# A change to a kernel

A Trainium2 kernel in raw Bass. Each change is traced through the code before it is run; then its result is given, and at the end why.

## The inputs

From the reference program:

~~~python
kernel_name = 'mk_gnn_preln_d2_gnn_r32_62fa8a'
~~~

The reference program's inputs, by name, type and shape:

~~~text
x: float32 [1250, 128]
src: int32 [20000]
dst: int32 [20000]
edge_attr_4: float32 [20000, 4]
L0_gnn_W: float32 [128, 128]
L0_gnn_b_W: float32 [128]
L0_gnn_a_src: float32 [128]
L0_gnn_a_dst: float32 [128]
L0_gnn_a_b: float32 [1]
L0_gnn_res_W: float32 [128, 128]
L0_gnn_res_b: float32 [128]
L0_gnn_Wi: float32 [384, 128]
L0_gnn_Wh_g: float32 [384, 128]
L0_gnn_bi: float32 [384]
L0_gnn_bh: float32 [384]
L1_gnn_W_edge: float32 [4, 128, 128]
L1_gnn_b_edge: float32 [4, 128]
L1_gnn_W_ih: float32 [384, 128]
L1_gnn_W_hh: float32 [384, 128]
L1_gnn_b_ih: float32 [384]
L1_gnn_b_hh: float32 [384]
~~~

## The kernel

This version passes the check below. Parts that the changes do not touch are left out, as marked.

~~~python
from contextlib import ExitStack
from collections import namedtuple
import numpy as np
import concourse.bass as bass
from concourse import mybir
ALU = mybir.AluOpType
ACT = mybir.ActivationFunctionType
AX = mybir.AxisListType
F32 = mybir.dt.float32
F16 = mybir.dt.float16
BF16 = mybir.dt.bfloat16
F8 = mybir.dt.float8e4
I32 = mybir.dt.int32
U16 = mybir.dt.uint16
P = 128
N = 1250
E = 20000
TYPES = 4
STEPS = 4
NT = -(-N // P)
NP = NT * P
LAST = N - (NT - 1) * P
ET = -(-E // P)
EFULL = E // P
EREST = E - EFULL * P
GROUP = 6
LANE_PARTS = 3
SIXTH = 10923
WIN = 64
NW = NP // WIN
ETP = -(-ET // GROUP) * GROUP
assert all((n * SIXTH) >> 16 == n // GROUP for n in range(2 * P))
SLOTS = NW * ETP
CELLS = NT * WIN
HALF = CELLS // 2
CH = 256
NCH = NP // CH
BASE = 16
SPLIT = 4096.0
UNIT = 512.0
LOW_NIBBLES = 0x0F0F
EARLY = 6
# ... lines 43 to 48 stand in the diff
def build(nc, x, src, dst, attr, W, b_W, a_src, a_dst, a_b, res_W, res_b, Wi, Wh_g, bi, bh,
          W_edge, b_edge, W_ih, W_hh, b_ih, b_hh, out):
    with ExitStack() as ctx:
        def sb(name, shape, dt):
            return ctx.enter_context(nc.sbuf_tensor(name, shape, dt))
# ... lines 54 to 57 left out
        def sems(tag, names):
            return namedtuple("Semaphores", names)(*(sem(tag + n) for n in names.split()))
        ident = sb("ident", [P, P], F32)
        diff = sb("diff", [P, P], F32)
        ones = sb("ones", [P, P], F32)
        iota = sb("iota", [P, CELLS], F16)
# ... lines 64 to 68 left out
        pick = sb("pick", [P, TYPES, TYPES], F16)
# ... lines 70 to 75 stand in the diff
        def carve(shape, dt, size):
            lo, n = used[0], size * int(np.prod(shape))
# ... lines 78 to 98 left out
        aS = carve([2, CH], F32, 4)
# ... lines 100 to 115 left out
        table = sb("table", [1, 3, NW], I32)
        fields = sb("fields", [P, 3, ETP], F32)
# ... lines 118 to 129 stand in the diff
            "p (a i n b) -> p a i n b", a=2, i=NT, b=2)
# ... lines 131 to 158 stand in the diff
        var_e = sb("var_e", [P, NT], F32)
# ... lines 160 to 167 stand in the diff
            "p (u l) -> p u l", u=GROUP)
        total = sb("total", [P, 2], F32)
        verdict = sb("verdict", [1, 2], F32)
        general = sb("general", [1, 1], I32)
        wn = sb("wn", [P, NWT, P], F32)
        wT = sb("wT", [P, NWT, P], F32)
        brow = sb("brow", [NB, P], F32)
        bcol = sb("bcol", [P, NB], F32)
# ... lines 176 to 178 left out
        big = ps("big", [P, 4, 512])
        small = ps("small", [P, 4, 512])
        psA, psB, psC, psD = (small[:, q] for q in range(4))
# ... lines 182 to 193 stand in the diff
        F = sems("f_", "ps out")
        V = sems("v_", "total total_ps verdict general")
        Z = sems("z_", "weights cells slot pair window counts sums kept biased zero nodes nodes_sb taken")
        block = ctx.enter_context(nc.Block())
        def fwin(f):
            return f.rearrange("p (i d) -> p i d", i=NT)
        def there(n):
            return not isinstance(n, int) or 0 <= n < NT
        def later(n, k=1):
            return not isinstance(n, int) or n >= k
# ... lines 204 to 207 left out
        def slow_tile(s, J, t):
            return NT + (s * NT + J) * TYPES + t
# ... lines 210 to 216 stand in the diff
            sp.wait_ge(C.pads, 4)
# ... lines 218 to 239 left out
        def _(pool):
# ... lines 241 to 250 left out
            g.iota(row_down[:], pattern=[[-P, 2]], base=2 * P, channel_multiplier=-1, **kw).then_inc(C.iota, 1)
            g.iota(iota[:], pattern=[[1, CELLS]], base=0, channel_multiplier=0, **kw).then_inc(C.iota, 1)
            g.memset(one_row[:], 1.0).then_inc(C.const, 1)
# ... lines 254 to 261 stand in the diff
                g.memset(pick[:, t, t:t + 1], UNIT).then_inc(C.const, 1)
            def window_cells(j, half):
                if later(j, 2):
# ... lines 265 to 307 stand in the diff
                    last = g.tensor_tensor(cell_w[:, half], fields[:, 2],
                                           base_w[:, bass.ds(2 * J + half, 1)].to_broadcast([P, ETP]), ALU.subtract)
                last.then_inc(Z.cells, 1)
            pool.wait_ge(V.general, 1)
            flag = pool.value_load(general[0:1, 0:1], min_val=0, max_val=1)
# ... lines 313 to 320 stand in the diff
                    with pool.Fori(0, NT) as J:
                        with pool.Fori(0, TYPES) as t:
                            slow_cells(slow_tile(s, J, t), J)
        @block.scalar
        def _(act):
# ... lines 326 to 343 left out
            def layernorm_relu(r, tiles=range(NT)):
                act.wait_ge(S0.norm, r + 1)
                for i in tiles:
                    last = a.activation(hn[:, i], xn[:, i], ACT.Relu, bias=nmr[:, i:i + 1],
                                        scale=rstd[:, i:i + 1])
                last.then_inc(S0.hn, 1)
            def evac(J, half):
                act.wait_ge(K.window, 2 * J + half + 1)
                if J > 0:
                    act.wait_ge(K.digits, J)
                o = packed[:].rearrange("p (i d) -> p i d", i=NT)[:, :, half * WIN:(half + 1) * WIN]
# ... lines 355 to 413 stand in the diff
                       ).then_inc(S0.w_sb, 1)
            act.wait_ge(S0.w_T, 1)
            a.copy(wT[:, 0:2], psD[:, 0:2 * P].rearrange("p (m o) -> p m o", o=P)).then_inc(S0.w_sb, 1)
            a.copy(bcol[:], psD[:, 2 * P:2 * P + NB]).then_inc(S0.bias_sb, 1)
            layernorm_relu(0)
            act.wait_ge(S0.h_T, 1)
            a.copy(hT[:], smallf[:, 0:NP]).then_inc(S0.h_sb, 1)
# ... lines 421 to 459 stand in the diff
                if not first:
# ... lines 461 to 463 left out
                a.activation(hnb[:, q], bank_n[:, CH:2 * CH], ACT.Identity, bias=gb[:, layer, 3:4],
                             scale=0.5).then_inc(G.rz, 1)
            def cell_new(g, q, first=False):
                act.wait_ge(G.vv, g + 1)
# ... lines 468 to 475 stand in the diff
                    cell_new(c, c % 2, c < 2)
            def slow_counts(n):
                act.wait_ge(Z.window, 2 * n + 3)
                o = count32.rearrange("p (i d) -> p i d", i=NT)
                for half in range(2):
                    last = a.copy(o[:, :, half * WIN:(half + 1) * WIN].rearrange("p (b i) d -> p b i d", b=2),
                                  big[:, 2 * half:2 * half + 2, 0:HALF].rearrange("p b (i d) -> p b i d", d=WIN))
                last.then_inc(Z.counts, 1)
# ... lines 484 to 503 stand in the diff
                a.activation(h16[0][:, tiles, 0], hn[:, tiles], ACT.Copy, scale=SPLIT).then_inc(T.init, 1)
            act.wait_ge(X.hT_ps, 1)
# ... lines 506 to 552 left out
        def _(dve):
            v = nc.vector
            n = [0]
            def link(ins):
                n[0] += 1
                ins.then_inc(S0.chain, 1)
# ... lines 559 to 564 stand in the diff
            link(v.tensor_scalar(tmp_i[:, 1], dst_r, WIN - 1, None, ALU.bitwise_and))
# ... lines 566 to 591 left out
            v.scalar_tensor_tensor(fields_r[:, 1], notb[:, 2], float(BASE ** 3 - BASE ** 2), fields_r[:, 1],
                                   ALU.mult, ALU.add).then_inc(S0.rows, 1)
# ... lines 594 to 600 stand in the diff
            link(v.tensor_tensor(rg_f[:, 1], up, rg_f[:, 0], ALU.subtract))
            link(v.tensor_scalar(rg_i[:, 0], rg_f[:, 1], GROUP - 1.0, float(SIXTH), ALU.add, ALU.mult))
# ... lines 603 to 648 left out
            def read_digits(n):
                dve.wait_ge(K.evac, 2 * n + 2)
                pk = packed[:].rearrange("p (i d) -> p i d", i=NT)
                v.tensor_scalar(nibbles[:, 0, :, n * P:(n + 1) * P], pk, LOW_NIBBLES, None, ALU.bitwise_and)
# ... lines 653 to 681 stand in the diff
                v.scalar_tensor_tensor(lmax_col[:], logit_col[:], SLOPE, logit_col[:], ALU.mult,
# ... lines 683 to 733 stand in the diff
                    dve.wait_ge(G.vv, g)
                v.scalar_tensor_tensor(uu, rz[:, q, 0], 1.0, hnb[:, q], ALU.add, ALU.mult).then_inc(G.uu, 1)
# ... lines 736 to 740 left out
            def cell_back(c, g, q):
# ... lines 742 to 745 left out
                v.scalar_tensor_tensor(ee, rz[:, q, 1], 1.0, dd, ALU.add, ALU.mult).then_inc(G.ee, 1)
                dve.wait_ge(G.ee, g + 1)
# ... lines 748 to 773 stand in the diff
                    if c > 1:
                        layer_sum(c - 2)
                cell_back(NCH - 1, NCH - 1, (NCH - 1) % 2)
                layer_sum(NCH - 2)
                layer_sum(NCH - 1)
            def slow_hots(n, kind):
                dve.wait_ge(Z.cells, n + 1)
                dve.sem_inc(Z.taken, 1)
                for half in range(2):
                    with dve.Fori(0, ETP // GROUP) as k:
                        for u in range(GROUP):
# ... lines 785 to 788 left out
                            v.tensor_scalar(lane_slot[:, u], iota[:, 0:P],
                                            fields[:, 0, bass.ds(GROUP * k + u, 1)], None,
                                            ALU.is_equal).then_inc(Z.pair, 1)
            dve.wait_ge(V.general, 1)
# ... lines 793 to 801 stand in the diff
                v.memset(by_type[:, TYPES * ETP:], 1.0).then_inc(Z.weights, 1)
# ... lines 803 to 821 stand in the diff
            last.then_inc(S0.stats, 1)
# ... lines 823 to 886 left out
        def _(pe):
# ... lines 888 to 903 left out
            def spans():
                for lo in range(0, NP, 512):
                    yield lo, min(NP, lo + 512)
# ... lines 907 to 920 left out
            for lo, hi in spans():
                last = mm(smallf[:, lo:hi], wT[:, W_GAT], hT[:, lo:hi], start=True, stop=True)
            last.then_inc(S0.WhT_ps, 1)
# ... lines 924 to 932 stand in the diff
            def window(j, half, tiles_of):
                if later(j, 2):
                    pe.wait_ge(K.evac, j - 1)
                for b in range(2):
                    mm(big[:, 2 * half + b, 0:HALF], zero16[:, 0:P], zero16[:], start=True, stop=False,
                       skip_group_check=True)
                first, tiles, ahead = tiles_of
                with pe.Fori(0, tiles, GROUP) as k:
# ... lines 941 to 943 left out
                    for u in range(0, GROUP, 2):
# ... lines 945 to 951 left out
                        last.then_inc(K.slot, 2)
                for b in range(2):
# ... lines 954 to 1003 stand in the diff
                for m in range(4):
# ... lines 1005 to 1032 stand in the diff
                bank_rz, bank_n = cell_banks(layer, q)
                r, z, nx, nh = bank_rz[:, 0:CH], bank_rz[:, CH:2 * CH], bank_n[:, 0:CH], bank_n[:, CH:2 * CH]
# ... lines 1035 to 1044 left out
                mm(z, wT[:, wx + 1], aS[:, q], start=False, stop=True, **kw).then_inc(G.gates, 1)
# ... lines 1046 to 1075 stand in the diff
                        nodes_turn(c - 2)
                nodes_turn(NCH - 2)
                nodes_turn(NCH - 1)
            def slow_window(n):
                for half in range(2):
                    pe.wait_ge(Z.counts, n + 1)
                    for b in range(2):
                        mm(big[:, 2 * half + b, 0:HALF], zero16[:, 0:P], zero16[:], start=True, stop=False,
                           skip_group_check=True)
                    with pe.Fori(0, ETP // GROUP) as k:
                        for u in range(GROUP):
# ... lines 1087 to 1091 left out
                            last.then_inc(Z.slot, 1)
                    for b in range(2):
# ... lines 1094 to 1121 stand in the diff
            pe.wait_ge(G.vv, NCH)
# ... lines 1123 to 1260 left out
~~~

## The check

Each version is built for the chip and then run in the instruction-level simulator with its race detector on. The run must end, and the outputs must be finite and agree with the reference within bounds. A version can fail by a data race, a semaphore race, a deadlock, NaN or inf, wrong values, a read of memory that it has not written, or a refusal by the build. The simulator fills memory that was never written with NaN and refuses most reads of bytes that still belong to an earlier tile. The race detector takes semaphore waits and drains, with what follows from them, as order. Queue order serves between TensorE's matmuls and transposes, except in the row-tile case below; on another engine it does not order a compute instruction's write after an earlier compute instruction's read, whatever the distance. It also counts as data races, when nothing orders them, two engines on one PSUM bank and 32-partition quadrant, reads included; two matmuls from different row tiles of one tiling mode into one bank and quadrant; and two Pool instructions in which different Q7 cores both read or both write the same 16 partitions, the cores being counted from each operand's start partition. A wait on an engine's compute instruction covers its earlier compute instructions. Most reads of SBUF or PSUM bytes last written under another tensor's name are refused, padding included.

## Change 1, to the kernel above

~~~diff
--- before.py
+++ after.py
@@ -43,6 +43,7 @@
 SLOPE = 0.2
 EPS = 1e-5
 FAR = 1e30
+LOWEST = -1e20
 PAD_DST = 1 << 13
 W_GAT, W_RES, W_GI, W_GH, W_EDGE, W_IH, W_HH, NWT = 0, 1, 2, 5, 8, 12, 15, 18
 B_W, A_SRC, A_DST, B_RES, B_GI, B_GH, B_IH, B_HH, B_EDGE, NB = 0, 1, 2, 3, 4, 7, 10, 13, 16, 20
@@ -70,6 +71,8 @@
         eps = sb("eps", [P, NT], F32)
         power = sb("power", [P, NT], F32)
         few = sb("few", [P, 1], F32)
+        ident16 = sb("ident16", [P, P], F16)
+        a_rows = sb("a_rows", [P, P], F32)
         far = sb("far", [P, 1], F32)
         store = sb("store", [P, ETP * P], BF16)
         used = [0]
@@ -118,12 +121,11 @@
         cell_w = sb("cell_w", [P, 2, ETP], F32)
         cell_hot = sb("cell_hot", [P, GROUP, CELLS], BF16)
         packed = sb("packed", [P, NT * P], U16)
-        wide = sb("wide", [P, 2 * NT * P], F32)
+        wide = sb("wide", [P, NT * P + (TYPES + 1) * ETP], F32)
         pair_sum = sb("pair_sum", [P, NT * P], U16)
-        halves = wide[:, 0:NT * P].bitcast(U16).rearrange("p (u n) -> p u n", u=2)
-        count = sb("count", [P, 3, NT * P], F16)
+        count = sb("count", [P, NT * P], F32)
         count_sum = sb("count_sum", [P, NT], F32)
-        excess = wide[:, NT * P:NT * P + NT * P // 2].bitcast(BF16)
+        excess = sb("excess", [P, NT * P], BF16)
         excess_sum = sb("excess_sum", [P, NT], F32)
         nibbles = sb("nibbles", [P, 2, NT, NP], U16)
         A8 = nibbles[:].rearrange("p a i n -> p (a i n)").bitcast(F8).rearrange(
@@ -131,28 +133,24 @@
         deg = sb("deg", [TYPES, NP], F32)
         absent = sb("absent", [P, NT * P], F32)
         masked = absent
-        top = sb("top", [P, P], F32)
+        s_rows = sb("s_rows", [P, NT * P], F32)
         top_col = sb("top_col", [P, 1], F32)
         logit_col = sb("logit_col", [P, 1], F32)
         lmax_col = sb("lmax_col", [P, 1], F32)
         shift_col = sb("shift_col", [P, 2], F32)
-        diag = sb("diag", [P, 2, P], F32)
         exp_a = sb("exp_a", [P, NT * P], F32)
         exp_b = sb("exp_b", [P, NT * P], F32)
-        denom = sb("denom", [P, P], F32)
-        denom_r = sb("denom_r", [P, P], F32)
-        s_src = sb("s_src", [P, NT], F32)
-        s_neg = sb("s_neg", [P, NT], F32)
-        s_neg2 = sb("s_neg2", [P, NT], F32)
+        denom = sb("denom", [P, 1], F32)
+        denom_r = sb("denom_r", [P, 1], F32)
         s_dst = sb("s_dst", [P, NT], F32)
         ab_col = sb("ab_col", [P, 1], F32)
         xn = sb("xn", [P, NT, P], F32)
         hn = sb("hn", [P, NT, P], F32)
         hT = sb("hT", [P, NP], F32)
         WhT = sb("WhT", [P, NP], F32)
-        Wh = sb("Wh", [P, NT, P], F32)
-        attnT = sb("attnT", [P, NP], F32)
-        prob = WhT
+        Wh = sb("Wh", [P, NT, P + 1], F32)
+        attn = sb("attn", [P, NT, P], F32)
+        probT = WhT
         biasT = WhT
         stats = sb("stats", [P, NT, 6], F32)
         mv = sb("mv", [P, NT, 2], F32)
@@ -160,8 +158,8 @@
         rstd = sb("rstd", [P, NT], F32)
         nmr = sb("nmr", [P, NT], F32)
         count32 = wide[:, 0:NT * P]
-        assert 2 * NT * P >= NT * P + (TYPES + 1) * ETP
         by_type = wide[:, NT * P:NT * P + (TYPES + 1) * ETP]
+        pair_f8 = pair_sum[:].bitcast(F8).rearrange("p (i d b) -> p i d b", i=NT, b=2)
         spare = nibbles[:].rearrange("p a i n -> p (a i n)")
         sums = spare[:, 0:2 * TYPES * NP].bitcast(F32).rearrange("p (t n) -> p t n", t=TYPES)
         lane_slot = spare[:, 2 * TYPES * NP:2 * TYPES * NP + GROUP * P].bitcast(BF16).rearrange(
@@ -182,12 +180,12 @@
         smallf = small[:].rearrange("p b c -> p (b c)")
         bigf = big[:].rearrange("p b c -> p (b c)")
         L = sems("ld_", "attr src dst x w0 w1 w2 w3 w4 w5 w6 bias ab bedge out")
-        C = sems("c_", "iota pads const ident pool0 free")
+        C = sems("c_", "iota pads const ident ident16 pool0 free")
         S0 = sems("s0_", "chain rows ranks ranks_T best best_T table fields_T fields "
                   "w_T w_sb bias_sb hn stats var rstd norm lanes "
-                  "h_T h_sb WhT_ps WhT Wh_T Wh s_ps s_cols bias2_ps bias2")
-        K = sems("k_", "cellw taken pair slot window evac digits psum_ count excess absent masked top topT colmax "
-                 "logit lmax shift diag shiftrow gaps gap exps probs agg denom recip attn conv deg degsb counted")
+                  "h_T h_sb WhT_ps WhT Wh_T Wh a_rows s_ps s_rows s_dst bias2_ps bias2")
+        K = sems("k_", "cellw taken pair slot window evac digits conv countT absent counted excess rowmax logit "
+                 "lmax shift exps larger probs probT probsb agg denom recip attn deg degsb")
         G = sems("g_", "B_ps B_sb a_ps aS gates rz uu vv n dd ee h turn")
         T = sems("t_", "ps hi lo init init_lo")
         X = sems("x_", "ps sum stats hT_ps hT")
@@ -210,7 +208,13 @@
         def slow_edges(n, half, k, u):
             return (n * 2 + half) * ETP + k * GROUP + u
         def cell_banks(layer, q):
-            return (big[:, 2], big[:, 3]) if layer == 0 and q == 0 else (psC, psD)
+            if layer == 1:
+                return psC, psD
+            return ((big[:, 2], big[:, 3]), (psB, psC))[q]
+        def nodes_bank(c):
+            return (psA, psD)[c % 2][:, 0:CH]
+        def degree_bank(n):
+            return big[0:TYPES, 2 + n // 4 % 2]
         @block.sync
         def _(sp):
             rest = EFULL - P
@@ -254,8 +258,9 @@
             g.memset(zero16[:], 0.0).then_inc(C.const, 1)
             g.memset(eps[:], EPS).then_inc(C.const, 1)
             g.memset(power[:], -0.5).then_inc(C.const, 1)
-            g.memset(few[:], 1.0 - TYPES * (BASE - 1)).then_inc(C.const, 1)
+            g.memset(few[:], 1.0 - BASE).then_inc(C.const, 1)
             g.memset(ones[:], 1.0).then_inc(C.const, 1)
+            g.memset(Wh[:, :, P:P + 1], 1.0).then_inc(C.const, 1)
             g.memset(pick[:], 0.0).then_inc(C.pool0, 1)
             pool.wait_ge(C.pool0, 1)
             for t in range(TYPES):
@@ -265,43 +270,15 @@
                     pool.wait_ge(K.window, j - 1)
                 g.tensor_tensor(cell_w[:, half], fields[:, 2],
                                 base_w[:, bass.ds(j, 1)].to_broadcast([P, ETP]), ALU.subtract).then_inc(K.cellw, 1)
-            def probabilities(n, counts):
-                pool.wait_ge(K.exps, n + 1)
-                if later(n):
-                    pool.wait_ge(K.agg, n)
-                g.tensor_tensor(prob[:], exp_a[:], counts, ALU.mult).then_inc(K.probs, 1)
-            def mask_scores(n):
-                pool.wait_ge(K.absent, n + 1)
-                g.tensor_tensor(fwin(masked[:]), s_src[:].unsqueeze(2).to_broadcast([P, NT, P]),
-                                fwin(absent[:]), ALU.subtract).then_inc(K.masked, 1)
             def norm_scale(r):
                 pool.wait_ge(S0.stats, r + 1)
                 g.tensor_tensor(var_e[:], mv[:, :, 1], eps[:], ALU.add).then_inc(S0.var, 1)
                 pool.wait_ge(S0.var, r + 1)
                 g.tensor_tensor(rstd[:], var_e[:], power[:], ALU.pow).then_inc(S0.rstd, 1)
-            def turn(J, r):
-                if there(J):
-                    window_cells(2 * J + 1, 1)
-                if there(J - 2):
-                    mask_scores(J - 2)
-                if there(J + 1):
-                    window_cells(2 * J + 2, 0)
-                if there(J - 3):
-                    probabilities(J - 3, count[:, r])
             norm_scale(0)
             pool.wait_ge(S0.fields, 2)
-            window_cells(0, 0)
-            for J in range(2):
-                turn(J, J)
-            pool.wait_ge(S0.s_cols, 3)
-            for J in range(2, 4):
-                turn(J, J % 3)
-            loops = (NT - 5) // 3
-            with pool.Fori(0, loops) as k:
-                for u in range(3):
-                    turn(3 * k + 4 + u, (1 + u) % 3)
-            for J in range(4 + 3 * loops, NT + 3):
-                turn(J, J % 3)
+            for j in range(NW):
+                window_cells(j, j % 2)
             def slow_cells(n, J):
                 pool.wait_ge(Z.window, 2 * n + 1)
                 for half in range(2):
@@ -313,8 +290,6 @@
             with pool.If(flag):
                 with pool.Fori(0, NT) as J:
                     slow_cells(J, J)
-                    mask_scores(NT + J)
-                    probabilities(NT + J, count32)
             norm_scale(1)
             with pool.If(flag):
                 with pool.Fori(0, STEPS) as s:
@@ -355,59 +330,54 @@
                 a.copy(o.rearrange("p (b i) d -> p b i d", b=2),
                        big[:, 2 * half:2 * half + 2, 0:HALF].rearrange("p b (i d) -> p b i d", d=WIN)
                        ).then_inc(K.evac, 1)
-            def count_all(n):
+            def absences(n):
+                act.wait_ge(K.countT, n + 1)
+                if later(n):
+                    act.wait_ge(K.exps, n)
+                a.activation(absent[:], smallf[:, 0:NP], ACT.Relu, bias=far[:, 0:1], scale=-FAR).then_inc(K.absent, 1)
+            def counts_out(n, total=None):
+                if later(n):
+                    act.wait_ge(K.probs, n)
+                a.activation(count[:], smallf[:, 0:NP], ACT.Copy, accum_out=total).then_inc(K.counted, 1)
+            def excesses(n):
+                act.wait_ge(K.counted, n + 1)
                 if n > 0:
                     act.wait_ge(K.excess, n)
-                a.activation(excess, count[:, n % 3], ACT.Copy,
-                             accum_out=count_sum[:, n:n + 1]).then_inc(K.counted, 1)
-            def absences(n, counts):
-                if later(n):
-                    act.wait_ge(K.top, n)
-                a.activation(absent[:], counts, ACT.Relu, bias=far[:, 0:1], scale=-FAR).then_inc(K.absent, 1)
-            def excesses(n):
-                act.wait_ge(K.counted, n + 1)
-                a.activation(excess, count[:, n % 3], ACT.Relu, bias=few[:, 0:1],
+                a.activation(excess[:], count[:], ACT.Relu, bias=few[:, 0:1],
                              accum_out=excess_sum[:, n:n + 1]).then_inc(K.excess, 1)
-            def diagonals(n):
+            def exponentials(n):
                 act.wait_ge(K.shift, n + 1)
                 if later(n):
-                    act.wait_ge(K.shiftrow, n)
-                a.activation(diag[:, 0], ident[:], ACT.Copy, scale=shift_col[:, 0:1])
-                a.activation(diag[:, 1], ident[:], ACT.Copy, scale=shift_col[:, 1:2]).then_inc(K.diag, 1)
-            def gaps(n):
-                act.wait_ge(K.shiftrow, n + 1)
+                    act.wait_ge(K.probT, n)
+                a.activation(exp_a[:], masked[:], ACT.Exp, bias=shift_col[:, 0:1])
+                a.activation(exp_b[:], masked[:], ACT.Exp, bias=shift_col[:, 1:2], scale=SLOPE).then_inc(K.exps, 1)
+            def probs_out(n):
+                act.wait_ge(K.probT, n + 1)
                 if later(n):
-                    act.wait_ge(K.probs, n)
-                    act.wait_ge(K.gap, n)
-                for i in range(NT):
-                    a.activation(exp_a[:, i * P:(i + 1) * P], psA[:, 0:P], ACT.Relu,
-                                 bias=s_neg[:, i:i + 1], scale=-1.0)
-                    last = a.activation(exp_b[:, i * P:(i + 1) * P], psA[:, P:2 * P], ACT.Relu,
-                                        bias=s_neg2[:, i:i + 1], scale=-1.0)
-                last.then_inc(K.gaps, 1)
-            def exponential(n):
-                act.wait_ge(K.gap, n + 1)
-                a.activation(exp_a[:], exp_a[:], ACT.Exp, scale=-1.0).then_inc(K.exps, 1)
-            def degrees(n):
-                act.wait_ge(K.deg, n + 1)
-                a.copy(deg[:, bass.ts(n, P)], psD[0:TYPES, 0:P]).then_inc(K.degsb, 1)
+                    act.wait_ge(K.agg, n)
+                a.copy(probT[:], smallf[:, 0:NP]).then_inc(K.probsb, 1)
+            def attn_out(n, J):
+                act.wait_ge(K.recip, n + 1)
+                a.activation(attn[:, bass.ds(J, 1)].rearrange("p a d -> p (a d)"), psD[:, 0:P], ACT.Copy,
+                             scale=denom_r[:, 0:1]).then_inc(K.attn, 1)
+            def degrees(lo, hi):
+                act.wait_ge(K.deg, hi)
+                a.copy(deg[:, lo * P:hi * P], degree_bank(lo)[:, 0:(hi - lo) * P]).then_inc(K.degsb, 1)
             def turn(J):
                 if there(J - 1):
                     evac(J - 1, 1)
+                if there(J - 3):
+                    probs_out(J - 3)
+                if there(J - 4):
+                    attn_out(J - 4, J - 4)
                 if there(J - 2):
-                    degrees(J - 2)
-                    act.wait_ge(K.count, J - 1)
-                    absences(J - 2, count[:, (J - 2) % 3])
-                if there(J - 3):
-                    gaps(J - 3)
+                    exponentials(J - 2)
                 if there(J):
                     evac(J, 0)
-                if there(J - 3):
-                    exponential(J - 3)
-                if there(J - 2):
-                    count_all(J - 2)
-                    excesses(J - 2)
-                    diagonals(J - 2)
+                if there(J - 1):
+                    absences(J - 1)
+                    counts_out(J - 1, count_sum[:, J - 1:J])
+                    excesses(J - 1)
             def weights(k):
                 act.wait_ge(S0.w_T, 2 + k)
                 a.copy(wT[:, 2 + 4 * k:6 + 4 * k], big[:, k % 2].rearrange("p (m o) -> p m o", o=P)
@@ -421,39 +391,25 @@
             act.wait_ge(S0.WhT_ps, 1)
             act.wait_ge(S0.bias_sb, 1)
             a.activation(WhT[:], smallf[:, 0:NP], ACT.Identity, bias=bcol[:, B_W:B_W + 1]).then_inc(S0.WhT, 1)
+            act.wait_ge(C.const, 7 + TYPES)
+            a.activation(a_rows[:], ones[:], ACT.Copy, scale=bcol[:, A_SRC:A_SRC + 1]).then_inc(S0.a_rows, 1)
             act.wait_ge(S0.s_ps, 1)
             act.wait_ge(L.ab, 16)
-            sc = psD[:, 0:2 * NT].rearrange("p (i c) -> p i c", c=2)
-            a.activation(s_src[:], sc[:, :, 0], ACT.Copy).then_inc(S0.s_cols, 1)
-            a.activation(s_neg[:], sc[:, :, 0], ACT.Copy, scale=-1.0)
-            a.activation(s_neg2[:], sc[:, :, 0], ACT.Copy, scale=-SLOPE).then_inc(S0.s_cols, 1)
-            a.activation(s_dst[:], sc[:, :, 1], ACT.Identity, bias=ab_col[:, 0:1]).then_inc(S0.s_cols, 1)
+            a.copy(s_rows[:], smallf[:, 0:NP]).then_inc(S0.s_rows, 1)
+            a.activation(s_dst[:], psD[:, 0:NT], ACT.Identity, bias=ab_col[:, 0:1]).then_inc(S0.s_dst, 1)
             act.wait_ge(S0.Wh_T, 1)
-            a.copy(Wh[:], smallf[:, 0:NP].rearrange("p (i o) -> p i o", o=P)).then_inc(S0.Wh, 1)
-            for J in range(NT):
+            a.copy(Wh[:, :, 0:P], smallf[:, 0:NP].rearrange("p (i o) -> p i o", o=P)).then_inc(S0.Wh, 1)
+            for J in range(NT + 1):
                 turn(J)
-            evac(NT - 1, 1)
-            act.wait_ge(K.count, NT - 1)
-            absences(NT - 2, count[:, (NT - 2) % 3])
-            gaps(NT - 3)
-            exponential(NT - 3)
-            diagonals(NT - 2)
-            degrees(NT - 2)
-            act.wait_ge(K.count, NT)
-            absences(NT - 1, count[:, (NT - 1) % 3])
-            count_all(NT - 2)
-            excesses(NT - 2)
-            gaps(NT - 2)
             weights(0)
             weights(1)
-            exponential(NT - 2)
-            diagonals(NT - 1)
-            count_all(NT - 1)
-            excesses(NT - 1)
+            degrees(0, 4)
+            turn(NT + 1)
             weights(2)
             weights(3)
-            gaps(NT - 1)
-            degrees(NT - 1)
+            degrees(4, 8)
+            turn(NT + 2)
+            degrees(8, 10)
             def cell_gates(layer, g, q, first=False):
                 bank_rz, bank_n = cell_banks(layer, q)
                 act.wait_ge(G.gates, g + 1)
@@ -468,8 +424,9 @@
                 if not first:
                     act.wait_ge(G.h, g - 1)
                 a.activation(nn[:, q], vv[:, q], ACT.Tanh).then_inc(G.n, 1)
-            def first_cells():
+            def first_cells(after_first):
                 cell_gates(0, 0, 0, True)
+                after_first()
                 for c in range(NCH):
                     if c + 1 < NCH:
                         cell_gates(0, c + 1, (c + 1) % 2, c == 0)
@@ -484,20 +441,18 @@
             act.wait_ge(V.general, 1)
             flag = act.value_load(general[0:1, 0:1], min_val=0, max_val=1)
             with act.If(flag):
-                exponential(NT - 1)
+                attn_out(NT - 1, NT - 1)
                 act.wait_ge(Z.weights, 1)
                 with act.Fori(0, NT) as J:
-                    act.wait_ge(K.probs, NT + J)
                     slow_counts(J)
-                    act.wait_ge(Z.counts, J + 2)
-                    absences(NT + J, count32)
-                    diagonals(NT + J)
-                    gaps(NT + J)
-                    exponential(NT + J)
-                first_cells()
+                    absences(NT + J)
+                    counts_out(NT + J)
+                    exponentials(NT + J)
+                    probs_out(NT + J)
+                    attn_out(NT + J, J)
+                first_cells(lambda: None)
             with act.If(1 - flag):
-                exponential(NT - 1)
-                first_cells()
+                first_cells(lambda: attn_out(NT - 1, NT - 1))
             for k, tiles in enumerate((slice(0, EARLY), slice(EARLY, NT))):
                 layernorm_relu(1, range(tiles.start, tiles.stop))
                 act.wait_ge(S0.hn, 2 + k)
@@ -559,6 +514,7 @@
                 dve.wait_ge(S0.chain, n[0])
             dve.wait_ge(C.iota, 6)
             v.tensor_scalar(ident[:], diff[:], 0.0, None, ALU.is_equal).then_inc(C.ident, 1)
+            v.tensor_scalar(ident16[:], diff[:], 0.0, UNIT, ALU.is_equal, ALU.mult).then_inc(C.ident16, 1)
             v.memset(far[:], FAR).then_inc(C.free, 1)
             dve.wait_ge(L.dst, 48)
             v.tensor_scalar(tmp_i[:, 0], dst_r, 6, None, ALU.logical_shift_right)
@@ -594,7 +550,7 @@
             dve.wait_ge(S0.ranks_T, 1)
             v.tensor_reduce(best40[:], psA[0:2 * NW, 0:2 * P], AX.X, ALU.max).then_inc(S0.best, 1)
             dve.wait_ge(S0.best_T, 1)
-            dve.wait_ge(C.const, 6 + TYPES)
+            dve.wait_ge(C.const, 7 + TYPES)
             up, down = psB[0:1, 0:NW], psB[0:1, NW:2 * NW]
             link(v.tensor_scalar(rg_f[:, 1], down, -1.0, 2.0 * P, ALU.mult, ALU.add))
             link(v.tensor_tensor(rg_f[:, 0], rg_f[:, 1], up, ALU.min))
@@ -653,29 +609,17 @@
                 v.tensor_scalar(nibbles[:, 1, :, n * P:(n + 1) * P], pk, 4, LOW_NIBBLES,
                                 ALU.logical_shift_right, ALU.bitwise_and).then_inc(K.digits, 1)
                 dve.wait_ge(K.digits, n + 1)
+                if later(n):
+                    dve.wait_ge(K.countT, n)
                 v.tensor_tensor(pair_sum[:].rearrange("p (i d) -> p i d", i=NT), nibbles[:, 0, :, n * P:(n + 1) * P],
                                 nibbles[:, 1, :, n * P:(n + 1) * P], ALU.add).then_inc(K.conv, 1)
-                dve.wait_ge(K.conv, n + 1)
-                v.tensor_scalar(halves[:, 0], pair_sum[:], 255, None, ALU.bitwise_and)
-                v.tensor_scalar(halves[:, 1], pair_sum[:], 8, None, ALU.logical_shift_right).then_inc(K.psum_, 1)
-                dve.wait_ge(K.psum_, n + 1)
-                if later(n, 3):
-                    dve.wait_ge(K.probs, n - 2)
-                    dve.wait_ge(K.excess, n - 2)
-                v.tensor_tensor(count[:, n % 3], halves[:, 0], halves[:, 1], ALU.add).then_inc(K.count, 1)
-            def gap(n):
-                dve.wait_ge(K.gaps, n + 1)
-                v.tensor_tensor(exp_a[:], exp_a[:], exp_b[:], ALU.min).then_inc(K.gap, 1)
-            def source_max(n):
-                dve.wait_ge(K.masked, n + 1)
-                if later(n):
-                    dve.wait_ge(K.topT, n)
-                v.tensor_reduce(top[:], masked[:].rearrange("p (i d) -> p d i", i=NT), AX.X,
-                                ALU.max).then_inc(K.top, 1)
-            def shifts(n, J):
-                dve.wait_ge(K.topT, n + 1)
-                v.tensor_reduce(top_col[:], psC[:, 0:P], AX.X, ALU.max).then_inc(K.colmax, 1)
-                dve.wait_ge(K.colmax, n + 1)
+            def row_max(n, J):
+                dve.wait_ge(K.absent, n + 1)
+                if not isinstance(n, int):
+                    dve.sem_inc(Z.taken, 1)
+                v.tensor_tensor_reduce(masked[:], s_rows[:], absent[:], 1.0, LOWEST, ALU.subtract, ALU.max,
+                                       top_col[:, 0:1]).then_inc(K.rowmax, 1)
+                dve.wait_ge(K.rowmax, n + 1)
                 sd = s_dst[:, bass.ds(J, 1)]
                 v.tensor_tensor(logit_col[:], top_col[:], sd, ALU.add).then_inc(K.logit, 1)
                 dve.wait_ge(K.logit, n + 1)
@@ -683,51 +627,52 @@
                                        ALU.max).then_inc(K.lmax, 1)
                 dve.wait_ge(K.lmax, n + 1)
                 if later(n):
-                    dve.wait_ge(K.diag, n)
+                    dve.wait_ge(K.exps, n)
                 v.tensor_tensor(shift_col[:, 0:1], sd, lmax_col[:], ALU.subtract)
                 v.scalar_tensor_tensor(shift_col[:, 1:2], sd, SLOPE, lmax_col[:], ALU.mult,
                                        ALU.subtract).then_inc(K.shift, 1)
-            def normalise(n, J):
+            def weigh(n):
+                dve.wait_ge(K.exps, n + 1)
+                v.tensor_tensor(exp_a[:], exp_a[:], exp_b[:], ALU.max).then_inc(K.larger, 1)
+                dve.wait_ge(K.larger, n + 1)
+                dve.wait_ge(K.counted, n + 1)
+                v.tensor_tensor(exp_a[:], exp_a[:], count[:], ALU.mult).then_inc(K.probs, 1)
+            def reciprocals(n):
                 dve.wait_ge(K.agg, n + 1)
-                v.tensor_scalar(denom[:], psB[:, P:2 * P], 1e-30, None, ALU.max).then_inc(K.denom, 1)
+                v.tensor_scalar(denom[:], psD[:, P:P + 1], 1e-30, None, ALU.max).then_inc(K.denom, 1)
                 dve.wait_ge(K.denom, n + 1)
+                if later(n):
+                    dve.wait_ge(K.attn, n)
                 v.reciprocal(denom_r[:], denom[:]).then_inc(K.recip, 1)
-                dve.wait_ge(K.recip, n + 1)
-                v.tensor_tensor(attnT[:, bass.ts(J, P)], psB[:, 0:P], denom_r[:], ALU.mult).then_inc(K.attn, 1)
             def turn(J):
                 if there(J):
                     one_hots(2 * J, 0, ranges[2 * J])
                 if there(J - 1):
                     read_digits(J - 1)
-                if J >= NT and there(J - 2):
-                    source_max(J - 2)
-                if there(J - 3):
-                    gap(J - 3)
-                if J < NT and there(J - 2):
-                    source_max(J - 2)
                 for j in (2 * J + 1, 2 * J + 2):
                     if j < NW:
                         ranges[j] = edge_tiles(dve, j)
-                if J >= NT and there(J - 2):
-                    shifts(J - 2, J - 2)
+                if there(J - 2):
+                    weigh(J - 2)
                 if there(J):
                     one_hots(2 * J + 1, 1, ranges[2 * J + 1])
-                if there(J - 4):
-                    normalise(J - 4, J - 4)
-                if J < NT and there(J - 2):
-                    shifts(J - 2, J - 2)
+                if there(J - 1):
+                    row_max(J - 1, J - 1)
+                if there(J - 3):
+                    reciprocals(J - 3)
             ranges = {0: edge_tiles(dve, 0)}
-            for J in range(NT + 2):
+            for J in range(NT + 1):
                 turn(J)
             dve.wait_ge(K.counted, NT)
             dve.wait_ge(K.excess, NT)
             v.tensor_reduce(total[:, 0:1], count_sum[:], AX.X, ALU.add)
             v.tensor_reduce(total[:, 1:2], excess_sum[:], AX.X, ALU.add).then_inc(V.total, 1)
             dve.wait_ge(V.total_ps, 1)
-            v.tensor_scalar(verdict[:, 0:1], psC[0:1, 2 * P:2 * P + 1], float(E), None, ALU.not_equal)
-            v.tensor_scalar(verdict[:, 1:2], psC[0:1, 2 * P + 1:2 * P + 2], 0.0, None, ALU.is_gt).then_inc(V.verdict, 1)
+            v.tensor_scalar(verdict[:, 0:1], big[0:1, 0, 0:1], float(E), None, ALU.not_equal)
+            v.tensor_scalar(verdict[:, 1:2], big[0:1, 0, 1:2], 0.0, None, ALU.is_gt).then_inc(V.verdict, 1)
             dve.wait_ge(V.verdict, 1)
             v.tensor_tensor(general[:], verdict[:, 0:1], verdict[:, 1:2], ALU.max).then_inc(V.general, 1)
+            turn(NT + 1)
             def cell_front(layer, g, q, first=False):
                 dve.wait_ge(G.rz, g + 1)
                 if later(g):
@@ -748,26 +693,24 @@
                 v.scalar_tensor_tensor(hT[:, cs], ee, 0.5, nn[:, q], ALU.mult, ALU.add).then_inc(G.h, 1)
             def attention_in(c):
                 dve.wait_ge(G.a_ps, c + 1)
-                dve.wait_ge(K.attn, CH // P * (c + 1))
                 if c >= 2:
                     dve.wait_ge(G.gates, c - 1)
-                v.scalar_tensor_tensor(aS[:, c % 2], big[:, c % 2, 0:CH], bcol[:, B_RES:B_RES + 1],
-                                       attnT[:, c * CH:(c + 1) * CH], ALU.add, ALU.add).then_inc(G.aS, 1)
+                v.tensor_scalar(aS[:, c % 2], big[:, c % 2, 0:CH], bcol[:, B_RES:B_RES + 1], None,
+                                ALU.add).then_inc(G.aS, 1)
             def layer_sum(c):
                 dve.wait_ge(X.ps, c + 1)
                 v.tensor_tensor(xn[:, 2 * c:2 * c + 2], xn[:, 2 * c:2 * c + 2],
-                                (psA, psB)[c % 2][:, 0:CH].rearrange("p (i d) -> p i d", d=P),
-                                ALU.add).then_inc(X.sum, 1)
+                                nodes_bank(c).rearrange("p (i d) -> p i d", d=P), ALU.add).then_inc(X.sum, 1)
                 dve.wait_ge(X.sum, c + 1)
                 for i in (2 * c, 2 * c + 1):
                     last = v.bn_stats(stats[:, i], xn[:, i])
                 last.then_inc(X.stats, 1)
-            def first_cells(before_last):
+            def first_cells(after_first):
                 for c in range(NCH):
                     cell_front(0, c, c % 2, c < 2)
+                    if c == 0:
+                        after_first()
                     if c + 2 < NCH:
-                        if c + 2 == NCH - 1:
-                            before_last()
                         attention_in(c + 2)
                     if c > 0:
                         cell_back(c - 1, c - 1, (c - 1) % 2)
@@ -793,9 +736,7 @@
             flag = dve.value_load(general[0:1, 0:1], min_val=0, max_val=1)
             with dve.If(flag):
                 turn(NT + 2)
-                turn(NT + 3)
                 dve.wait_ge(K.deg, NT)
-                dve.wait_ge(K.psum_, NT)
                 for t in range(TYPES):
                     v.tensor_scalar(by_type[:, t * ETP:(t + 1) * ETP], fields[:, 1], float(BASE ** t), None,
                                     ALU.is_equal)
@@ -803,19 +744,16 @@
                 dve.wait_ge(Z.weights, 1)
                 with dve.Fori(0, NT) as J:
                     slow_hots(J, TYPES)
-                    source_max(NT + J)
-                    shifts(NT + J, J)
-                    gap(NT + J)
-                    normalise(NT + J, J)
-                dve.wait_ge(K.attn, 2 * NT)
+                    row_max(NT + J, J)
+                    weigh(NT + J)
+                    reciprocals(NT + J)
                 attention_in(0)
                 attention_in(1)
                 first_cells(lambda: None)
             with dve.If(1 - flag):
                 attention_in(0)
                 attention_in(1)
-                turn(NT + 2)
-                first_cells(lambda: turn(NT + 3))
+                first_cells(lambda: turn(NT + 2))
             dve.wait_ge(X.stats, NCH)
             for i in range(NT):
                 last = v.bn_aggr(mv[:, i], stats[:, i])
@@ -924,9 +862,13 @@
             pe.wait_ge(S0.WhT, 1)
             pe.wait_ge(S0.bias_sb, 1)
             for i in range(NT):
-                last = mm(psD[:, 2 * i:2 * i + 2], WhT[:, i * P:(i + 1) * P], bcol[:, A_SRC:A_DST + 1],
-                          start=True, stop=True)
+                mm(psD[:, i:i + 1], WhT[:, i * P:(i + 1) * P], bcol[:, A_DST:A_DST + 1], start=True, stop=True,
+                   skip_group_check=True)
+            pe.wait_ge(S0.a_rows, 1)
+            for lo, hi in spans():
+                last = mm(smallf[:, lo:hi], a_rows[:], WhT[:, lo:hi], start=True, stop=True)
             last.then_inc(S0.s_ps, 1)
+            pe.wait_ge(S0.s_rows, 1)
             for i in range(NT):
                 last = t_.transpose(smallf[:, i * P:(i + 1) * P], WhT[:, i * P:(i + 1) * P], ident[:])
             last.then_inc(S0.Wh_T, 1)
@@ -954,50 +896,50 @@
                     last = mm(big[:, 2 * half + b, 0:HALF], zero16[:, 0:P], zero16[:], start=False, stop=True,
                               skip_group_check=True)
                 last.then_inc(K.window, 1)
+            def count_turn(n):
+                pe.wait_ge(K.conv, n + 1)
+                if n >= 2:
+                    pe.wait_ge(K.probsb, n - 1)
+                for i in range(NT):
+                    for b in range(2):
+                        last = mm(smallf[:, i * P:(i + 1) * P], pair_f8[:, i, :, b], ident16[:], start=(b == 0),
+                                  stop=(b == 1), skip_group_check=True)
+                last.then_inc(K.countT, 1)
+            def prob_turn(n, counted):
+                pe.wait_ge(K.probs, n + 1)
+                pe.wait_ge(K.absent, counted)
+                pe.wait_ge(K.counted, counted)
+                for i in range(NT):
+                    last = t_.transpose(smallf[:, i * P:(i + 1) * P], exp_a[:, i * P:(i + 1) * P], ident[:])
+                last.then_inc(K.probT, 1)
             def aggregate(n):
-                pe.wait_ge(K.probs, n + 1)
+                pe.wait_ge(K.probsb, n + 1)
                 if later(n):
                     pe.wait_ge(K.attn, n)
                 for i in range(NT):
-                    mm(psB[:, 0:P], Wh[:, i], prob[:, i * P:(i + 1) * P], start=(i == 0), stop=(i == NT - 1),
-                       skip_group_check=True)
-                for i in range(NT):
-                    last = mm(psB[:, P:2 * P], ones[:], prob[:, i * P:(i + 1) * P], start=(i == 0),
+                    last = mm(psD[:, 0:P + 1], probT[:, i * P:(i + 1) * P], Wh[:, i], start=(i == 0),
                               stop=(i == NT - 1), skip_group_check=True)
                 last.then_inc(K.agg, 1)
-            def top_turn(n):
-                pe.wait_ge(K.top, n + 1)
-                if later(n):
-                    pe.wait_ge(K.colmax, n)
-                t_.transpose(psC[:, 0:P], top[:], ident[:]).then_inc(K.topT, 1)
-            def shift_rows(n):
-                pe.wait_ge(K.diag, n + 1)
-                if later(n):
-                    pe.wait_ge(K.gaps, n)
-                mm(psA[:, 0:2 * P], ones[:], diag[:].rearrange("p c n -> p (c n)"), start=True, stop=True,
-                   skip_group_check=True).then_inc(K.shiftrow, 1)
-            def degrees(n):
-                pe.wait_ge(K.conv, n + 1)
-                if n > 0:
-                    pe.wait_ge(K.degsb, n)
-                for k in range(TYPES * NT):
-                    t, i = k // NT, k % NT
-                    last = mm(psD[0:TYPES, 0:P], pick[:, t], A8[:, t % 2, i, bass.ts(n, P), t // 2],
-                              start=(k == 0), stop=(k == TYPES * NT - 1), skip_group_check=True)
-                last.then_inc(K.deg, 1)
+            def degrees(lo, hi):
+                pe.wait_ge(K.degsb, lo // 8)
+                for n in range(lo, hi):
+                    for k in range(TYPES * NT):
+                        t, i = k // NT, k % NT
+                        last = mm(degree_bank(n)[:, n % 4 * P:(n % 4 + 1) * P], pick[:, t],
+                                  A8[:, t % 2, i, n * P:(n + 1) * P, t // 2],
+                                  start=(k == 0), stop=(k == TYPES * NT - 1), skip_group_check=True)
+                    last.then_inc(K.deg, 1)
             def turn(J):
-                if there(J - 2):
-                    degrees(J - 2)
-                if there(J - 3):
-                    shift_rows(J - 3)
                 if there(J):
                     window(2 * J, 0, edge_tiles(pe, 2 * J))
-                if there(J - 4):
-                    aggregate(J - 4)
+                if there(J - 1):
+                    count_turn(J - 1)
+                if there(J - 3):
+                    aggregate(J - 3)
                 if there(J):
                     window(2 * J + 1, 1, edge_tiles(pe, 2 * J + 1))
                 if there(J - 2):
-                    top_turn(J - 2)
+                    prob_turn(J - 2, min(J, NT))
             def weights(k):
                 if k >= 2:
                     pe.wait_ge(S0.w_sb, k)
@@ -1005,28 +947,32 @@
                     last = t_.transpose(big[:, k % 2, m * P:(m + 1) * P], wn[:, 2 + 4 * k + m], ident[:])
                 last.then_inc(S0.w_T, 1)
             pe.wait_ge(S0.lanes, LANE_PARTS)
-            pe.wait_ge(C.const, 6 + TYPES)
+            pe.wait_ge(C.const, 7 + TYPES)
             pe.wait_ge(S0.Wh, 1)
-            pe.wait_ge(S0.s_cols, 3)
+            pe.wait_ge(S0.s_dst, 1)
+            pe.wait_ge(C.ident16, 1)
             pe.sem_inc(K.slot, GROUP)
-            for J in range(NT + 1):
+            for J in range(NT):
                 turn(J)
             pe.wait_ge(K.evac, NW)
             for s in (L.w2, L.w3, L.w4, L.w5, L.w6):
                 pe.wait_ge(s, 16)
             weights(0)
             weights(1)
-            shift_rows(NT - 2)
+            count_turn(NT - 1)
             aggregate(NT - 3)
-            top_turn(NT - 1)
-            shift_rows(NT - 1)
+            degrees(0, 4)
+            prob_turn(NT - 2, NT)
             weights(2)
             weights(3)
+            degrees(4, 8)
             aggregate(NT - 2)
             pe.wait_ge(V.total, 1)
-            mm(psC[:, 2 * P:2 * P + 2], ones[:], total[:], start=True, stop=True,
+            pe.wait_ge(S0.w_sb, 4)
+            mm(big[:, 0, 0:2], ones[:], total[:], start=True, stop=True,
                skip_group_check=True).then_inc(V.total_ps, 1)
-            degrees(NT - 1)
+            prob_turn(NT - 1, NT)
+            degrees(8, 10)
             def gates(layer, c, g, q, back=0):
                 wx, wh = ((W_GI, W_GH), (W_IH, W_HH))[layer]
                 h = hT[:, c * CH:(c + 1) * CH]
@@ -1046,30 +992,30 @@
             def residual(c):
                 if c >= 2:
                     pe.wait_ge(G.aS, c - 1)
-                mm(big[:, c % 2, 0:CH], wT[:, W_RES], hT[:, c * CH:(c + 1) * CH], start=True,
-                   stop=True).then_inc(G.a_ps, 1)
+                pe.wait_ge(K.attn, CH // P * (c + 1))
+                mm(big[:, c % 2, 0:CH], wT[:, W_RES], hT[:, c * CH:(c + 1) * CH], start=True, stop=False,
+                   skip_group_check=True)
+                for i in range(2):
+                    last = mm(big[:, c % 2, i * P:(i + 1) * P], attn[:, 2 * c + i], ident[:], start=False, stop=(i == 1),
+                              skip_group_check=True)
+                last.then_inc(G.a_ps, 1)
             def nodes_turn(c):
                 pe.wait_ge(G.h, c + 1)
-                if c == 0:
-                    pe.wait_ge(K.gaps, NT)
-                if c == 1:
-                    pe.wait_ge(K.attn, NT)
                 if c >= 2:
                     pe.wait_ge(X.sum, c - 1)
                 for i in range(2):
-                    last = t_.transpose((psA, psB)[c % 2][:, i * P:(i + 1) * P],
+                    last = t_.transpose(nodes_bank(c)[:, i * P:(i + 1) * P],
                                         hT[:, c * CH + i * P:c * CH + (i + 1) * P], ident[:])
                 last.then_inc(X.ps, 1)
-            def first_cells(after_second):
+            def first_cells(after_first):
                 residual(0)
                 residual(1)
+                pe.wait_ge(K.degsb, 3)
+                pe.wait_ge(K.probsb, NT)
                 for c in range(NCH):
-                    if c == 1:
-                        pe.wait_ge(K.colmax, NT)
-                        pe.wait_ge(K.degsb, NT)
                     gates(0, c, c, c % 2, back=2 * (c >= 2))
-                    if c == 1:
-                        after_second()
+                    if c == 0:
+                        after_first()
                     if c + 2 < NCH:
                         residual(c + 2)
                     if c >= 2:
@@ -1094,28 +1040,32 @@
                         last = mm(big[:, 2 * half + b, 0:HALF], zero16[:, 0:P], zero16[:], start=False,
                                   stop=True, skip_group_check=True)
                     last.then_inc(Z.window, 1)
+            def slow_count_turn(n, J):
+                pe.wait_ge(Z.counts, J + 2)
+                pe.wait_ge(K.probsb, n)
+                for i in range(NT):
+                    last = t_.transpose(smallf[:, i * P:(i + 1) * P], count32[:, i * P:(i + 1) * P], ident[:])
+                last.then_inc(K.countT, 1)
             pe.wait_ge(V.general, 1)
             flag = pe.value_load(general[0:1, 0:1], min_val=0, max_val=1)
             with pe.If(flag):
                 aggregate(NT - 1)
                 pe.wait_ge(S0.w_sb, 5)
+                pe.wait_ge(K.degsb, 3)
                 pe.sem_inc(Z.slot, GROUP)
                 pe.sem_inc(Z.window, 1)
                 pe.sem_inc(Z.counts, 1)
                 pe.sem_inc(Z.biased, 1)
                 with pe.Fori(0, NT) as J:
                     slow_window(J)
-                    top_turn(NT + J)
-                    shift_rows(NT + J)
+                    slow_count_turn(NT + J, J)
+                    prob_turn(NT + J, NT + J + 1)
                     aggregate(NT + J)
-                pe.wait_ge(K.gaps, 2 * NT)
-                pe.wait_ge(K.colmax, 2 * NT)
                 pe.wait_ge(K.attn, 2 * NT)
                 first_cells(lambda: None)
             with pe.If(1 - flag):
                 pe.wait_ge(S0.w_sb, 5)
                 first_cells(lambda: aggregate(NT - 1))
-            pe.wait_ge(K.gaps, NT)
             pe.wait_ge(L.bedge, 16)
             pe.wait_ge(G.aS, NCH)
             pe.wait_ge(G.rz, NCH)
~~~

### Trace

1. The diff in order.
   - Constants and buffers: `LOWEST`, `ident16`, `a_rows`, `s_rows` and `attn` are added. `wide` shrinks, `count` becomes one fp32 buffer, `excess` gets its own memory, `Wh` gains column P, and `top`, `diag`, `s_src` and `s_neg` go.
   - Semaphores: countT, rowmax, larger, probT, probsb, ident16, a_rows, s_rows and s_dst are new.
   - Banks: layer 0 odd cells use psB/psC, nodes use psA/psD, degrees use big 2/3.
   - Pool: only `window_cells` remains in the main loop, `few` changes, and `Wh` gets a ones column.
   - ACT: reads counts from PSUM, does the exponentials, copies probabilities and scales attention.
   - DVE: `row_max`, `weigh`, `reciprocals`.
   - PE: count transpose, probability transpose, aggregation with destinations on partitions, and attention added inside `residual`.

2. Does the fp8 view decode counts? Bytes of `pair_sum` are 0..30. As float8e4, bytes 0..16 decode linearly in units of 2^-9, which 512 restores; byte 17 decodes as 18. `few` = 1-16 = -15 makes any decoded count of 16 or more a positive excess, so a nonlinear byte always raises the general flag. Decoded counts below 16 are exact. This holds.

3. Layout. `mm(smallf[..], pair_f8[:, i, :, b], ident16[:])` gives out[dst, src]. Each 128-column group starts and ends before the next begins, so the start flag clearing a bank's bits harms no open sum (the Trainium skill's PSUM page: bits are cleared, not data). 1280 columns use banks 0 to 2; psD is outside. `s_rows` is ones·a_src against WhT, so every partition holds s_src per source. It matches.

4. Constants. Increments on C.const: one_row, zero16, eps, power, few, ones, the Wh column and TYPES picks, which is 7+TYPES; the three changed waits use that. `Wh[:, :, 0:P]` and column P are disjoint, and PE waits for both. `ident16` is awaited before the loop.

5. Setup banks. The WhT copy is awaited before `a_rows` products enter smallf; `S0.s_rows` is awaited before the Wh transposes; `S0.s_dst` and `S0.Wh` before the loop. `bcol` is read on ACT behind `S0.bias_sb`. Nothing is open.

6. smallf reuse. `count_turn(1)` has no probsb wait; may it overwrite count 0 while ACT reads it? It waits conv 2, from `read_digits(1)`, which waits K.evac 4. The fourth evac is `evac(1, 1)`, in ACT turn 2, after `counts_out(0)` of turn 1, and a wait covers earlier ACT work. So no race. At J=2, `prob_turn(0, 2)` waits absent and counted 2. At J=3, `count_turn(2)` waits probsb 1. At the end, `prob_turn(9, 10)` waits 10 of each.

7. `count` on ACT: `excesses(n-1)` reads it, then `counts_out(n)` writes it. Queue order is not enough. `absences(n)` just before waits K.exps n, from `exponentials(n-1)`, which is issued after `excesses(n-1)`; that covers the read. DVE's reader is covered by K.probs n.

8. Other write-after-read pairs.
   - `absent`: exps n.
   - `exp_a`: probT n.
   - `exp_b`: the same wait, through K.larger and K.probs.
   - `probT`: agg n.
   - `pair_sum`: countT n.
   - `lmax_col`: absent n+1 follows exps n, which follows shift n.
   - `denom`: written after agg n+1, which required attn n and so recip n.
   - `denom_r`: attn n.
   - psD: aggregate waits attn n, and the DVE read precedes recip.
   All are ordered.

9. Deadlock, middle turn J.
   - ACT `probs_out(J-3)` needs `prob_turn(J-3)` from PE turn J-1, which needs `weigh(J-3)` and `absences(J-2)`, both of turn J-1.
   - DVE `row_max(J-1)` needs `absences(J-1)`, behind `evac(J,0)` and `count_turn(J-1)`. These need `window(2J)`, which PE runs on the `one_hots(2J)` of DVE, and `read_digits(J-1)`; both `one_hots(2J)` and `read_digits(J-1)` are earlier in DVE's turn.
   - PE `aggregate(J-3)` needs probsb J-2 and attn J-3. The latter comes from `attn_out(J-4)` with `reciprocals(J-4)` of DVE turn J-1.
   There is no cycle.

10. Tail. ACT turn 10's `absences(9)` needs `count_turn(9)`, which PE issues after evac 20 and two unblocked weight groups. `degrees(0,4)` goes to bank 2, `(4,8)` to bank 3, `(8,10)` to bank 2 after degsb 1. weights(2) raises w_sb to 4, awaited before the total enters big bank 0. DVE reads it before V.general, so `residual(0)` is later. `weigh(9)` follows V.general on DVE, and PE's `prob_turn(9)` follows the total matmul. That tail drains.

11. Cells. `degsb 3` and `probsb 10` precede gates 0 on big 2/3 and gates 1 on psB/psC. `aggregate(9)` follows gates 0; `reciprocals(9)` and `attn_out(9)` sit after the first cell front and first gates. `residual(4)` at c=2 waits attn 10, before `nodes_turn(1)` takes psD at c=3. `attn[:, 2c+i]` against ident yields [feature, node], added to the residual sum with start False; correct.

12. Numbers. An empty row gives top -1e20, lmax about -2e19, and exponent arguments of -1e30 and -2e29, so zero. The denominator is clamped at 1e-30 and attention is 0. For real edges max(exp_a, exp_b) is the leaky form and at most 1. No NaN arises.

13. Does `tensor_tensor_reduce` form a legal operation? Both inputs are SBUF fp32 from partition 0, with a per-partition accumulator. The Trainium skill does not say what this builder method accepts, so no fault can be shown. The stationary fp8 step of two elements lies along the free dimension.

14. Space: the changes add about +1.4 KiB net (s_rows +5120; wide -1880; diag, denom, denom_r and top about -2.5 KiB; small additions). The full total cannot be formed from the printed lines.

15. The slow branch: counts wait Z.counts J+2, probsb n, then prob and aggregate; the same chains hold. Random edges should not reach 16 parallel ones, so it probably stays unexecuted. The hidden layer-2 lines cannot be checked for a K.degsb threshold or a bank left by the moved nodes; the printed waits G.aS, G.rz and G.vv remain.

16. Weighing: no fault was shown. The riskiest new access is `count_turn(1)` over PSUM that ACT may still read, closed by K.evac 4 in `read_digits(1)`. The residual risks are space, the new DVE reduce and hidden waits. The forecast is a pass.

Verdict before the run: it passes the check (chance of passing: 77 in 100).

### Result

The version passed the check. It also gave the right result on a Trainium2 chip.

## Why change 1 passed

A near version failed with a data race:

~~~text
PsumBankConflict: PSUM bank conflict (core 0): PE WRITE(small) and the earlier DVE READ(small) both use PSUM bank 4, partitions 0-31, and nothing orders them: the earlier instruction is DVE instruction #432 and engine PE is only synchronized with DVE instructions through #431.
Prior Instruction I-3952 : DVE TensorTensor wait:S[x_ps]>=1 out=[dt.float32@xn_set:[[1280, 128], [1, 256]]] in=[dt.float32@xn_set:[[1280, 128], [1, 256]], dt.float32@small_set:[[2048, 128], [1, 256]]] op=AluOpType.add  update:S[x_sum]++1
[cut]
~~~

From that version to this one:

~~~diff
--- before.py
+++ after.py
@@ -213,5 +213,5 @@
             return ((big[:, 2], big[:, 3]), (psB, psC))[q]
         def nodes_bank(c):
-            return psA[:, c % 2 * CH:(c % 2 + 1) * CH]
+            return (psA, psD)[c % 2][:, 0:CH]
         def degree_bank(n):
             return big[0:TYPES, 2 + n // 4 % 2]
@@ -669,6 +669,6 @@
             v.tensor_reduce(total[:, 1:2], excess_sum[:], AX.X, ALU.add).then_inc(V.total, 1)
             dve.wait_ge(V.total_ps, 1)
-            v.tensor_scalar(verdict[:, 0:1], psD[0:1, 2 * P:2 * P + 1], float(E), None, ALU.not_equal)
-            v.tensor_scalar(verdict[:, 1:2], psD[0:1, 2 * P + 1:2 * P + 2], 0.0, None, ALU.is_gt).then_inc(V.verdict, 1)
+            v.tensor_scalar(verdict[:, 0:1], big[0:1, 0, 0:1], float(E), None, ALU.not_equal)
+            v.tensor_scalar(verdict[:, 1:2], big[0:1, 0, 1:2], 0.0, None, ALU.is_gt).then_inc(V.verdict, 1)
             dve.wait_ge(V.verdict, 1)
             v.tensor_tensor(general[:], verdict[:, 0:1], verdict[:, 1:2], ALU.max).then_inc(V.general, 1)
@@ -969,5 +969,6 @@
             aggregate(NT - 2)
             pe.wait_ge(V.total, 1)
-            mm(psD[:, 2 * P:2 * P + 2], ones[:], total[:], start=True, stop=True,
+            pe.wait_ge(S0.w_sb, 4)
+            mm(big[:, 0, 0:2], ones[:], total[:], start=True, stop=True,
                skip_group_check=True).then_inc(V.total_ps, 1)
             prob_turn(NT - 1, NT)
@@ -1051,4 +1052,5 @@
                 aggregate(NT - 1)
                 pe.wait_ge(S0.w_sb, 5)
+                pe.wait_ge(K.degsb, 3)
                 pe.sem_inc(Z.slot, GROUP)
                 pe.sem_inc(Z.window, 1)
~~~

The easiest place to break is the bank that `nodes_turn` writes while DVE still sums the previous chunk. `nodes_turn(c)` waits `pe.wait_ge(G.h, c + 1)` and, only for c >= 2, `pe.wait_ge(X.sum, c - 1)`; these prove `layer_sum(c - 2)` done and say nothing of `layer_sum(c - 1)`. What makes that enough is `return (psA, psD)[c % 2][:, 0:CH]`: chunks c and c-1 use different banks, and the latest earlier chunk that shares c's bank is c-2.

The near version had `psA[:, c % 2 * CH:(c % 2 + 1) * CH]`. The columns were disjoint but the bank was one, `small` bank 0, which the message counts as PSUM bank 4. `nodes_turn(1)` had no X.sum wait at all, and `nodes_turn(2)` waited for one sum while the second could be reading. The message shows this: a PE write of `small` against the DVE `add` from `small` into `xn`, with PE synchronized only through #431 and the read being #432. The read's own wait, `S[x_ps]>=1`, is that of `layer_sum(0)`, so the unordered write is that of `nodes_turn(1)`, which has no X.sum wait.

The deciding rule is in the message and on the PSUM page: two engines are kept apart per bank and 32-partition quadrant, reads included, whatever the columns. Before the change, psA and psB alternated in the same way. The new psD is free by then: `residual(4)` waits K.attn 10 before `nodes_turn(1)`.

The trace in hindsight. The forecast was right. Steps 6 to 11 carried it: the smallf handover, the tail and the psD handover recount correctly (evac 4, w_sb 4, attn 10, five chunks). The gap is in step 11: it closes psD's first use but never tests `layer_sum(c - 1)` against `nodes_turn(c)`, the hazard the near run exposes. Step 16 named another access as riskiest. The pass settles the doubts of steps 13, 14 and 15 on `tensor_tensor_reduce`, space and the hidden waits on the path that ran; whether the slow branch was executed is not shown. Steps 13 to 15 rested partly on unprinted lines or unknown builder rules.

To carry over. When a change moves an alternating PSUM buffer, compare the reuse distance that the wait proves (here `X.sum` c-1, two chunks back) with the number of banks, not column ranges, that the alternation covers.
